# A change to a kernel

A Trainium2 kernel in Tile. Each change is traced through the code before it is run; then its result is given, and at the end why.

## The inputs

From the reference program:

~~~python
kernel_name = 'mk_conv_preact_d2_conv_nhwc32_4b165c'
def setup_inputs(seed: int = 0):
    np.random.seed(seed)
    _w = jnp.asarray
    def _rec_inputs():
        import jax
        import jax.numpy as jnp
        _gk = jax.random.key(seed)
        x = -0.0002928 + 1 * jax.random.normal(jax.random.fold_in(_gk, 1), (16, 256, 32, 32), jnp.float32)
        return x
    x = _rec_inputs()
    def _L0_conv_setup():
        import jax, jax.numpy as jnp
        import numpy as np
        B, C, W, H = (16, 256, 32, 32)
        HEADS = 4
        key = jax.random.key(seed)
        ks = jax.random.split(key, 9)
        d = C // HEADS
        return {'x': jax.random.normal(ks[0], (B, C, W, H), jnp.float32), 'Wq': jax.random.normal(ks[1], (C, C), jnp.float32) * 0.05, 'bq': jax.random.normal(ks[2], (C,), jnp.float32) * 0.05, 'Wk': jax.random.normal(ks[3], (C, C), jnp.float32) * 0.05, 'bk': jax.random.normal(ks[4], (C,), jnp.float32) * 0.05, 'Wv': jax.random.normal(ks[5], (C, C), jnp.float32) * 0.05, 'bv': jax.random.normal(ks[6], (C,), jnp.float32) * 0.05, 'rel_h': jax.random.normal(ks[7], (1, HEADS, d, 1, H), jnp.float32), 'rel_w': jax.random.normal(ks[8], (1, HEADS, d, W, 1), jnp.float32)}
    _L0_conv_all = _L0_conv_setup()
    _L0_conv_in = {k: v for k, v in _L0_conv_all.items() if k in ('Wq', 'bq', 'Wk', 'bk', 'Wv', 'bv', 'rel_h', 'rel_w', )}
    del _L0_conv_all
    def _L1_conv_setup():
        import jax, jax.numpy as jnp
        import numpy as np
        B, C, W, H = (16, 256, 32, 32)
        HEADS = 4
        key = jax.random.key(seed)
        ks = jax.random.split(key, 9)
        d = C // HEADS
        return {'x': jax.random.normal(ks[0], (B, C, W, H), jnp.float32), 'Wq': jax.random.normal(ks[1], (C, C), jnp.float32) * 0.05, 'bq': jax.random.normal(ks[2], (C,), jnp.float32) * 0.05, 'Wk': jax.random.normal(ks[3], (C, C), jnp.float32) * 0.05, 'bk': jax.random.normal(ks[4], (C,), jnp.float32) * 0.05, 'Wv': jax.random.normal(ks[5], (C, C), jnp.float32) * 0.05, 'bv': jax.random.normal(ks[6], (C,), jnp.float32) * 0.05, 'rel_h': jax.random.normal(ks[7], (1, HEADS, d, 1, H), jnp.float32), 'rel_w': jax.random.normal(ks[8], (1, HEADS, d, W, 1), jnp.float32)}
    _L1_conv_all = _L1_conv_setup()
    _L1_conv_in = {k: v for k, v in _L1_conv_all.items() if k in ('Wq', 'bq', 'Wk', 'bk', 'Wv', 'bv', 'rel_h', 'rel_w', )}
    del _L1_conv_all
    return {
        "x": x,
        "L0_conv_Wq": _L0_conv_in["Wq"],
        "L0_conv_bq": _L0_conv_in["bq"],
        "L0_conv_Wk": _L0_conv_in["Wk"],
        "L0_conv_bk": _L0_conv_in["bk"],
        "L0_conv_Wv": _L0_conv_in["Wv"],
        "L0_conv_bv": _L0_conv_in["bv"],
        "L0_conv_rel_h": _L0_conv_in["rel_h"],
        "L0_conv_rel_w": _L0_conv_in["rel_w"],
        "L1_conv_Wq": _L1_conv_in["Wq"],
        "L1_conv_bq": _L1_conv_in["bq"],
        "L1_conv_Wk": _L1_conv_in["Wk"],
        "L1_conv_bk": _L1_conv_in["bk"],
        "L1_conv_Wv": _L1_conv_in["Wv"],
        "L1_conv_bv": _L1_conv_in["bv"],
        "L1_conv_rel_h": _L1_conv_in["rel_h"],
        "L1_conv_rel_w": _L1_conv_in["rel_w"],
    }
~~~

## The kernel

This version passes the check below. Parts that the changes do not touch are left out, as marked.

~~~python
from contextlib import ExitStack
from itertools import chain
import concourse.bass as bass
import concourse.tile as tile
from concourse import mybir
from concourse.masks import make_identity
from concourse._compat import with_exitstack
F32 = mybir.dt.float32
F32R = mybir.dt.float32r
I32 = mybir.dt.int32
AF = mybir.ActivationFunctionType
ALU = mybir.AluOpType
AX = mybir.AxisListType
P = 128
HALF = 512
G = 16
EPS = 1e-5
SHIFT = 36.0
DEN_LO = 1e-22
DEN_HI = 1e24
class Shape:
    def __init__(self, x, layers):
        self.B, self.C, self.W, self.H = x.shape
        self.N = self.W * self.H
        self.NL = len(layers)
        self.HEADS = layers[0]["rel_h"].shape[1]
        self.D = self.C // self.HEADS
        self.CC = self.C // P
        self.NT = self.N // P
        self.NH = self.N // HALF
        self.GT = self.H // G
        self.COUNT = self.C * self.W * self.GT
        assert (self.D, self.CC, self.NT, self.NH, self.NL) == (64, 2, 8, 2, 2)
def flat(ap):
    return ap.rearrange("p w h -> p (w h)")
def rows(t, h):
    return t.rearrange("p c (w h) -> p (c w) h", h=h)
@with_exitstack
def fast_path(ctx, tc, sh, x, out, W, den_all):
    nc = tc.nc
    B, C, H, N, CC, NT, NH, D, GT = (
        sh.B, sh.C, sh.H, sh.N, sh.CC, sh.NT, sh.NH, sh.D, sh.GT
# ... lines 43 to 62 stand in the diff
        for cc in range(CC):
            nc.sync.dma_start(xt[b][:, cc, :], flat(x[b, cc * P : (cc + 1) * P]))
    units = [(b, 0) for b in range(3)]
    for b in range(3, B):
# ... lines 67 to 112 stand in the diff
        nc.gpsimd.tensor_tensor(shift, negs.pop(u), rstd, ALU.mult)
        rss[u] = (rstd, shift)
        xns[u] = gnpool.tile([P, CC, N], F32, tag="gn", name=f"xn_{u}")
    def norm_apply(u, gs):
        rstd, shift = rss[u]
        for g in gs:
            nc.scalar.activation(
                grouped(xns[u], g),
                grouped(xt[units[u][0]], g),
                AF.Identity,
# ... lines 123 to 147 stand in the diff
                    stop=(cc == CC - 1),
# ... lines 149 to 190 stand in the diff
        if g == 0:
            vts[u] = vpool.tile([P, NT, C], F32, tag="v", name=f"v_{u}")
        pv = psum2(f"pv_{u}_{g}").rearrange("p a (b c) -> p (a b) c", c=C)
        for i in range(4):
            t = 4 * g + i
            for cc in range(CC):
                nc.tensor.matmul(
                    pv[:, i, :],
                    xns[u][:, cc, t * P : (t + 1) * P],
                    W.wv[l][:, cc, :],
                    start=(cc == 0 and i % 2 == 0),
                    stop=(cc == CC - 1 and i % 2 == 1),
                    skip_group_check=True,
                )
        def out_of_psum():
            nc.scalar.copy(vts[u][:, 4 * g : 4 * g + 4, :], pv)
        return out_of_psum
# ... lines 208 to 216 stand in the diff
            ab[:, :, H + half * XH : H + (half + 1) * XH]
            .unsqueeze(3)
            .to_broadcast([P, 2, XH, H]),
            ALU.add,
        )
# ... lines 222 to 246 stand in the diff
    def add_up(blk, j):
        u, pr, half = blk
        if j == 0:
            return
        if j == 1:
            accs[blk] = apool.tile([P, 2, HALF], F32, tag="acc", name=f"acc_{u}_{pr}_{half}")
# ... lines 253 to 302 stand in the diff
        xs = xt[b][:, pr, half * HALF : (half + 1) * HALF]
        o = outs.pop(blk)
        nc.vector.tensor_tensor(o, o, rdens.pop(blk), ALU.mult)
        nc.vector.scalar_tensor_tensor(xs, o, W.bv[l][:, pr : pr + 1], xs, ALU.add, ALU.add)
        if l == NL - 1 and half == NH - 1:
            nc.sync.dma_start(flat(out[b, pr * P : (pr + 1) * P]), xt[b][:, pr, :])
    blocks = [(u, pr, half) for u in range(NU) for pr in range(CC) for half in range(NH)]
    for n, blk in enumerate(blocks):
# ... lines 311 to 394 stand in the diff
    nc = tc.nc
    C, H, N, CC, NT, NH, D, GT, HEADS = (
        sh.C, sh.H, sh.N, sh.CC, sh.NT, sh.NH, sh.D, sh.GT, sh.HEADS
    )
    one = ctx.enter_context(tc.tile_pool(name="g_one", bufs=1))
    gn = ctx.enter_context(tc.tile_pool(name="g_gn", bufs=2))
    work = ctx.enter_context(tc.tile_pool(name="g_work", bufs=2))
    pp = ctx.enter_context(tc.tile_pool(name="g_p", bufs=5))
    ps2 = ctx.enter_context(tc.tile_pool(name="g_ps", bufs=2, space=bass.MemoryType.PSUM))
    ps1 = ctx.enter_context(tc.tile_pool(name="g_pt", bufs=2, space=bass.MemoryType.PSUM))
    pso = ctx.enter_context(tc.tile_pool(name="g_po", bufs=2, space=bass.MemoryType.PSUM))
    rel = []
    for l, lw in enumerate(layers):
        rel_l = one.tile([P, CC, N], F32, tag=f"rel{l}", name=f"g_rel{l}")
        for hd in range(HEADS):
            r0, pr = (hd % 2) * D, hd // 2
            rh = work.tile([P, H], F32, tag="rh", name=f"g_rh{l}{hd}")
            rw = work.tile([P, sh.W], F32, tag="rw", name=f"g_rw{l}{hd}")
            nc.sync.dma_start(rh[r0 : r0 + D], lw["rel_h"][0, hd].rearrange("d x y -> d (x y)"))
            nc.sync.dma_start(rw[r0 : r0 + D], lw["rel_w"][0, hd].rearrange("d x y -> d (x y)"))
            nc.vector.tensor_tensor(
                rel_l[r0 : r0 + D, pr, :].rearrange("p (w y) -> p w y", y=H),
                rh[r0 : r0 + D].unsqueeze(1).to_broadcast([D, sh.W, H]),
                rw[r0 : r0 + D].unsqueeze(2).to_broadcast([D, sh.W, H]),
                ALU.add,
            )
        rel.append(rel_l)
    def group_mean(src, name):
        red = work.tile([P, CC, G], F32, tag="red", name=f"g_red{name}")
        for cc in range(CC):
            nc.vector.tensor_reduce(
                red[:, cc, :],
                src[:, cc, :].rearrange("p (w g t) -> p g w t", g=G, t=GT),
                AX.XY,
                ALU.add,
            )
        pm = ps1.tile([P, HALF], F32, tag="t", name=f"g_pm{name}")
        for cc in range(CC):
            nc.tensor.matmul(
                pm[:, :G], W.avg, red[:, cc, :], start=(cc == 0), stop=(cc == CC - 1)
            )
        return pm[:, :G].unsqueeze(2).to_broadcast([P, G, GT])
    def per_column(t):
        return t.unsqueeze(1).to_broadcast([P, CC * sh.W, H])
    def layer(xb, l):
        pm = group_mean(xb, f"m{l}")
        mean = work.tile([P, H], F32, tag="mean", name=f"g_mean{l}")
        nc.vector.tensor_copy(mean.rearrange("p (g t) -> p g t", t=GT), pm)
        xc = gn.tile([P, CC, N], F32, tag="gn", name=f"g_xc{l}")
        nc.gpsimd.tensor_tensor(rows(xc, H), rows(xb, H), per_column(mean), ALU.subtract)
        sq = gn.tile([P, CC, N], F32, tag="gn", name=f"g_sq{l}")
        nc.gpsimd.tensor_tensor(sq, xc, xc, ALU.mult)
        pv = group_mean(sq, f"v{l}")
        var = work.tile([P, H], F32, tag="var", name=f"g_var{l}")
        nc.vector.tensor_scalar(
            var.rearrange("p (g t) -> p g t", t=GT), pv, EPS, None, ALU.add
        )
        rstd = work.tile([P, H], F32, tag="rstd", name=f"g_rstd{l}")
        nc.gpsimd.tensor_tensor(rstd, var, W.mhalf, ALU.pow)
        nc.gpsimd.tensor_tensor(rows(xc, H), rows(xc, H), per_column(rstd), ALU.mult)
        vt = one.tile([P, NT, C], F32, tag="v", name=f"g_v{l}")
        for t in range(NT):
            pt = ps1.tile([P, HALF], F32, tag="t", name=f"g_pv{l}{t}")
            for cc in range(CC):
                nc.tensor.matmul(
                    pt[:, :C],
                    xc[:, cc, t * P : (t + 1) * P],
                    W.wv[l][:, cc, :],
                    start=(cc == 0),
                    stop=(cc == CC - 1),
                )
            nc.scalar.copy(vt[:, t, :], pt[:, :C])
        kq = {}
        for pr in range(CC):
            for which, w, bias in (("k", W.wk, W.bk), ("q", W.wq, W.bq)):
                pk = ps2.tile([P, NH, HALF], F32, tag="s", name=f"g_p{which}{l}{pr}")
                for nh in range(NH):
                    for cc in range(CC):
                        nc.tensor.matmul(
                            pk[:, nh, :],
                            w[l][:, cc, pr * P : (pr + 1) * P],
                            xc[:, cc, nh * HALF : (nh + 1) * HALF],
# ... lines 477 to 479 left out
                t = one.tile([P, N], F32, tag=f"{which}{pr}", name=f"g_{which}{l}{pr}")
                nc.scalar.activation(
                    t.rearrange("p (a n) -> p a n", a=NH),
                    pk,
                    AF.Identity,
                    bias=bias[l][:, pr : pr + 1],
                )
                kq[which, pr] = t
        for hd in range(HEADS):
            for half in range(NH):
                block(xb, l, hd, half, kq, vt)
    def block(xb, l, hd, half, kq, vt):
        r0, pr = (hd % 2) * D, hd // 2
        rs = slice(r0, r0 + D)
        name = f"{l}_{hd}_{half}"
        ps_ = []
        for s in range(HALF // P):
            i0 = half * HALF + s * P
            ps = ps2.tile([P, NH, HALF], F32, tag="s", name=f"g_ps{name}_{s}")
            for nh in range(NH):
                jc = slice(nh * HALF, (nh + 1) * HALF)
                nc.tensor.matmul(
                    ps[:, nh, :], kq["q", pr][rs, i0 : i0 + P], kq["k", pr][rs, jc],
                    start=True, stop=False,
                )
                nc.tensor.matmul(
                    ps[:, nh, :], rel[l][rs, pr, i0 : i0 + P], kq["q", pr][rs, jc],
                    start=False, stop=True,
                )
            nmax = work.tile([P, 1], F32, tag="nmax", name=f"g_nmax{name}_{s}")
            nc.vector.tensor_reduce(nmax, ps, AX.XY, ALU.max, negate=True)
            p = pp.tile([P, N], F32, tag="p", name=f"g_p{name}_{s}")
            den = work.tile([P, 1], F32, tag="den", name=f"g_den{name}_{s}")
            nc.scalar.activation(
                p.rearrange("p (a n) -> p a n", a=NH), ps, AF.Exp, bias=nmax, accum_out=den
            )
            rden = work.tile([P, 1], F32, tag="rden", name=f"g_rden{name}_{s}")
            nc.vector.reciprocal(rden, den)
            nc.vector.tensor_scalar(p, p, rden, None, ALU.mult)
            ps_.append(p)
        po = pso.tile([P, HALF], F32, tag="o", name=f"g_po{name}")
        for j in range(NT):
            pt = ps1.tile([P, HALF], F32, tag="t", name=f"g_pt{name}_{j}")
            for s, p in enumerate(ps_):
                nc.tensor.transpose(
                    pt[:, s * P : (s + 1) * P], p[:, j * P : (j + 1) * P], W.ident
                )
            at = work.tile([P, HALF], F32, tag="at", name=f"g_at{name}_{j}")
            nc.vector.tensor_copy(at, pt)
            nc.tensor.matmul(
                po,
                vt[:, j, pr * P : (pr + 1) * P],
                at,
                start=(j == 0),
                stop=(j == NT - 1),
            )
        xs = xb[rs, pr, half * HALF : (half + 1) * HALF]
        nc.vector.scalar_tensor_tensor(
            xs, po[rs, :], W.bv[l][rs, pr : pr + 1], xs, ALU.add, ALU.add
        )
    with tc.For_i(0, sh.B, 1) as b:
        xb = one.tile([P, CC, N], F32, tag="x", name="g_x")
        for cc in range(CC):
            nc.sync.dma_start(
                xb[:, cc, :],
                x[bass.ds(b, 1), cc * P : (cc + 1) * P].rearrange("o p w h -> p (o w h)"),
            )
        for l in range(sh.NL):
            layer(xb, l)
        for cc in range(CC):
            nc.sync.dma_start(
                out[bass.ds(b, 1), cc * P : (cc + 1) * P].rearrange("o p w h -> p (o w h)"),
                xb[:, cc, :],
            )
class Weights:
    pass
@with_exitstack
def load_weights(ctx, tc, sh, layers, const):
    nc = tc.nc
    C, N, CC, D, HEADS, H = sh.C, sh.N, sh.CC, sh.D, sh.HEADS, sh.H
    stage = ctx.enter_context(tc.tile_pool(name="w_stage", bufs=3))
    psum = ctx.enter_context(tc.tile_pool(name="w_psum", bufs=2, space=bass.MemoryType.PSUM))
    W = Weights()
    W.ident = const.tile([P, P], F32, tag="ident", name="ident")
    make_identity(nc, W.ident)
    W.avg = const.tile([P, P], F32, tag="avg", name="avg")
    nc.vector.memset(W.avg, 1.0 / sh.COUNT)
    W.ones = const.tile([P, P], F32, tag="ones", name="ones")
    nc.vector.memset(W.ones, 1.0)
    W.mhalf = const.tile([P, H], F32, tag="mhalf", name="mhalf")
    nc.vector.memset(W.mhalf, -0.5)
    W.shift = const.tile([P, 1], F32, tag="shift", name="shift")
# ... lines 572 to 585 stand in the diff
            wn = stage.tile([P, CC, C], F32, tag="wn", name=f"wn{li}{name}")
            nc.sync.dma_start(wn, lw[name].rearrange("(oc p) c -> p oc c", p=P))
            w = const.tile([P, CC, C], F32, tag=f"{name}{li}", name=f"{name}{li}")
            pw = psum.tile([P, CC, C], F32, tag="pw", name=f"pw{li}{name}")
            for cc in range(CC):
                for oc in range(CC):
                    nc.tensor.transpose(
                        pw[:, cc, oc * P : (oc + 1) * P],
                        wn[:, oc, cc * P : (cc + 1) * P],
                        W.ident,
                    )
            nc.vector.tensor_copy(w, pw)
            into.append(w)
        for name, into in (("bq", W.bq), ("bk", W.bk), ("bv", W.bv)):
            t = const.tile([P, CC], F32, tag=f"{name}{li}", name=f"{name}{li}")
            nc.sync.dma_start(t, lw[name].rearrange("(cc p) -> p cc", p=P))
            into.append(t)
        rel = const.tile([P, CC, P], F32, tag=f"rel{li}", name=f"rel{li}")
        nc.vector.memset(rel, 0.0)
        for hd in range(HEADS):
            r0, pr = (hd % 2) * D, hd // 2
            nc.sync.dma_start(
                rel[r0 : r0 + D, pr, r0 : r0 + H],
                lw["rel_h"][0, hd].rearrange("d x y -> d (x y)"),
            )
            nc.sync.dma_start(
                rel[r0 : r0 + D, pr, r0 + H : r0 + H + sh.W],
                lw["rel_w"][0, hd].rearrange("d x y -> d (x y)"),
            )
        W.rel.append(rel)
    return W
@with_exitstack
def kernel_body(
    ctx: ExitStack,
    tc: tile.TileContext,
    x: bass.AP,
    layers: list,
    out: bass.AP,
):
    nc = tc.nc
    sh = Shape(x, layers)
    const = ctx.enter_context(tc.tile_pool(name="const", bufs=1))
    nblk = sh.NL * sh.B * sh.CC * sh.NH
    den_all = const.tile([P, nblk, 8], F32, tag="den_all", name="den_all")
    W = load_weights(tc, sh, layers, const)
    with tc.manual_schedule():
        fast_path(tc, sh, x, out, W, den_all)
    with ExitStack() as s:
        pool = s.enter_context(tc.tile_pool(name="chk", bufs=1))
        psum = s.enter_context(
            tc.tile_pool(name="chk_ps", bufs=1, space=bass.MemoryType.PSUM)
        )
        flatden = den_all.rearrange("p n e -> p (n e)")
        low = pool.tile([P, nblk * 8], F32, tag="low", name="low")
        nc.vector.tensor_scalar(low, flatden, DEN_LO, None, ALU.is_ge)
        good = pool.tile([P, nblk * 8], F32, tag="good", name="good")
        nc.vector.scalar_tensor_tensor(good, flatden, DEN_HI, low, ALU.is_le, ALU.mult)
        cnt = pool.tile([P, 1], F32, tag="cnt", name="cnt")
        nc.vector.tensor_reduce(cnt, good, AX.X, ALU.min)
        pc = psum.tile([P, 1], F32, tag="pc", name="pc")
        nc.tensor.matmul(pc[0:1, :], cnt, W.ones[:, 0:1], start=True, stop=True)
        flag = const.tile([1, 1], I32, tag="flag", name="flag")
        nc.vector.tensor_copy(flag, pc[0:1, :])
    ok = nc.values_load(flag[0:1, 0:1], min_val=0, max_val=P)
    with tc.If(ok < P):
        general_path(tc, sh, x, layers, out, W)
_PARTS = ["Wq", "bq", "Wk", "bk", "Wv", "bv", "rel_h", "rel_w"]
def kernel(**inputs):
    import numpy as _np
    import concourse.bacc as _bacc
    import concourse.tile as _tile
    from concourse import mybir as _mybir
    from concourse.bass_utils import run_bass_kernel_spmd as _run
    nc = _bacc.Bacc("TRN2", target_bir_lowering=False, num_devices=1)
    arrays = {}
    def given(name):
        a = _np.ascontiguousarray(inputs[name])
        arrays[f"in_{name}_dram"] = a
        return nc.dram_tensor(
            f"in_{name}_dram", a.shape, _mybir.dt.from_np(a.dtype), kind="ExternalInput"
# ... lines 666 to 673 left out
~~~

## The check

Each version is built for the chip and then run in the instruction-level simulator with its race detector on. The run must end, and the outputs must be finite and agree with the reference within bounds. A version can fail by a data race, a semaphore race, a deadlock, NaN or inf, wrong values, a read of memory that it has not written, or a refusal by the build. The simulator fills memory that was never written with NaN and refuses most reads of bytes that still belong to an earlier tile. Tile gives a tile its slot at its first write; tiles of one tag take their slots in the order in which the code first writes them, while other ready work may be reordered; a deadlock over slots is found when the kernel is built.

## Change 1, to the kernel above

~~~diff
--- before.py
+++ after.py
@@ -43,20 +43,19 @@
     )
     NL = sh.NL
     Q = NT // 2
-    SEEDED = Q - 1
     XH = HALF // H
-    xpool = ctx.enter_context(tc.tile_pool(name="xpool", bufs=4))
+    xpool = ctx.enter_context(tc.tile_pool(name="xpool", bufs=5))
     gnpool = ctx.enter_context(tc.tile_pool(name="gnpool", bufs=2))
     small = ctx.enter_context(tc.tile_pool(name="small", bufs=2))
     kqpool = ctx.enter_context(tc.tile_pool(name="kqpool", bufs=2))
     vpool = ctx.enter_context(tc.tile_pool(name="vpool", bufs=2))
     ppool = ctx.enter_context(tc.tile_pool(name="ppool", bufs=12))
-    apool = ctx.enter_context(tc.tile_pool(name="apool", bufs=2))
+    apool = ctx.enter_context(tc.tile_pool(name="apool", bufs=3))
     fpool = ctx.enter_context(tc.tile_pool(name="fpool", bufs=2))
+    opool = ctx.enter_context(tc.tile_pool(name="opool", bufs=4))
     dpool = ctx.enter_context(tc.tile_pool(name="dpool", bufs=2, space=bass.MemoryType.DRAM))
     ps_s = ctx.enter_context(tc.tile_pool(name="ps_s", bufs=3, space=bass.MemoryType.PSUM))
     ps_o = ctx.enter_context(tc.tile_pool(name="ps_o", bufs=1, space=bass.MemoryType.PSUM))
-    ps_m = ctx.enter_context(tc.tile_pool(name="ps_m", bufs=1, space=bass.MemoryType.PSUM))
     xt = {}
     def load_x(b):
         xt[b] = xpool.tile([P, CC, N], F32, tag="x", name=f"x_{b}")
@@ -67,46 +66,41 @@
         units += [(b - 3, 1), (b, 0)]
     units += [(b, 1) for b in range(B - 3, B)]
     NU = len(units)
-    ks, qs, abt, abh, abl, vts, xns = {}, {}, {}, {}, {}, {}, {}
+    ks, qs, abt, vts, xns = {}, {}, {}, {}, {}
     def psum2(name):
         return ps_s.tile([P, 2, HALF], F32, tag="s", name=name)
+    def psum_out(name):
+        return ps_o.tile([P, 2, HALF], F32, tag="o", name=name)
     reds, negs, sums, rss = {}, {}, {}, {}
     def grouped(t, g):
         return t.rearrange("p c (w g t) -> p g (c w) t", g=G, t=GT)[:, g]
-    def norm_sum(u, cc):
-        if cc == 0:
-            reds[u] = small.tile([P, CC, G], F32, tag="red", name=f"red_{u}")
-        nc.vector.tensor_reduce(
-            reds[u][:, cc, :],
-            xt[units[u][0]][:, cc, :].rearrange("p (w g t) -> p g w t", g=G, t=GT),
-            AX.XY,
-            ALU.add,
+    def of_group(u, g, func, into, **bias):
+        junk = small.tile([P, CC * sh.W, GT], F32, tag="junk", name=f"junk_{u}_{g}")
+        nc.scalar.activation(
+            junk, grouped(xt[units[u][0]], g), func, accum_out=into[:, g : g + 1], **bias
         )
-    def norm_mean(u):
-        red = reds.pop(u)
-        pm = ps_m.tile([P, HALF], F32, tag="m", name=f"pm_{u}")
-        for cc in range(CC):
+    def norm_sums(u, gs):
+        if u not in reds:
+            reds[u] = small.tile([P, G], F32, tag="red", name=f"red_{u}")
+        for g in gs:
+            of_group(u, g, AF.Identity, reds[u])
+    def mean_of_rows(pm, red):
+        for h in range(2):
             nc.tensor.matmul(
-                pm[:, :G], W.avg, red[:, cc, :], start=(cc == 0), stop=(cc == CC - 1)
-            )
+                pm[h * D : (h + 1) * D, :], W.avg[:, :D], red, start=True, stop=True
+            )
+    def norm_mean(u, pm):
+        mean_of_rows(pm, reds.pop(u))
         negs[u] = small.tile([P, G], F32, tag="neg", name=f"neg_{u}")
-        nc.scalar.mul(negs[u], pm[:, :G], -1.0)
+        nc.scalar.mul(negs[u], pm, -1.0)
         sums[u] = small.tile([P, G], F32, tag="sum", name=f"sum_{u}")
     def norm_squares(u, gs):
         for g in gs:
-            junk = small.tile([P, CC * sh.W, GT], F32, tag="junk", name=f"junk_{u}_{g}")
-            nc.scalar.activation(
-                junk,
-                grouped(xt[units[u][0]], g),
-                AF.Square,
-                bias=negs[u][:, g : g + 1],
-                accum_out=sums[u][:, g : g + 1],
-            )
-    def norm_var(u):
-        pm = ps_m.tile([P, HALF], F32, tag="m", name=f"pv_{u}")
-        nc.tensor.matmul(pm[:, :G], W.avg, sums.pop(u), start=True, stop=True)
+            of_group(u, g, AF.Square, sums[u], bias=negs[u][:, g : g + 1])
+    def norm_var(u, pm):
+        mean_of_rows(pm, sums.pop(u))
         var = small.tile([P, G], F32, tag="var", name=f"var_{u}")
-        nc.scalar.activation(var, pm[:, :G], AF.Identity, bias=W.eps)
+        nc.scalar.activation(var, pm, AF.Identity, bias=W.eps)
         rstd = small.tile([P, G], F32, tag="rstd", name=f"rstd_{u}")
         nc.gpsimd.tensor_tensor(rstd, var, W.mhalf[:, :G], ALU.pow)
         shift = small.tile([P, G], F32, tag="nshift", name=f"nshift_{u}")
@@ -123,25 +117,14 @@
                 bias=shift[:, g : g + 1],
                 scale=rstd[:, g : g + 1],
             )
-    class Banks:
-        def __init__(self, name, of_scores):
-            if of_scores:
-                self.both = psum2(name)
-                self.bank = [self.both[:, a, :] for a in range(2)]
-            else:
-                self.both = None
-                self.bank = [
-                    ps_m.tile([P, HALF], F32, tag="m", name=f"{name}_m"),
-                    ps_o.tile([P, HALF], F32, tag="o", name=f"{name}_o"),
-                ]
-    def project(u, pr, which, of_scores):
+    def project(u, pr, which, banks=psum2):
         l = units[u][1]
         w, bias = (W.wk, W.bk) if which == "k" else (W.wq, W.bq)
-        pk = Banks(f"p{which}_{u}_{pr}", of_scores)
+        pk = banks(f"p{which}_{u}_{pr}")
         for nh in range(NH):
             for cc in range(CC):
                 nc.tensor.matmul(
-                    pk.bank[nh],
+                    pk[:, nh, :],
                     w[l][:, cc, pr * P : (pr + 1) * P],
                     xns[u][:, cc, nh * HALF : (nh + 1) * HALF],
                     start=(cc == 0),
@@ -149,42 +132,26 @@
                 )
         def out_of_psum():
             t = kqpool.tile([P, N], F32, tag=which, name=f"{which}_{u}_{pr}")
-            halves = t.rearrange("p (a n) -> p a n", a=NH)
-            b = bias[l][:, pr : pr + 1]
-            if of_scores:
-                nc.scalar.activation(halves, pk.both, AF.Identity, bias=b)
-            else:
-                for nh in range(NH):
-                    nc.scalar.activation(halves[:, nh, :], pk.bank[nh], AF.Identity, bias=b)
+            nc.scalar.activation(
+                t.rearrange("p (a n) -> p a n", a=NH), pk, AF.Identity, bias=bias[l][:, pr : pr + 1]
+            )
             (ks if which == "k" else qs)[u, pr] = t
         return out_of_psum
     def positions(u, pr):
         l = units[u][1]
-        pa = Banks(f"pa_{u}_{pr}", False)
-        q = qs[u, pr]
+        pa = psum2(f"pa_{u}_{pr}").rearrange("p a (e r) -> p (a e) r", r=P)
         for j in range(NT):
-            at, e = divmod(j, Q)
-            o = pa.bank[at][:, e * P : (e + 1) * P]
-            chunk = q[:, j * P : (j + 1) * P]
-            rel = W.rel[l][:, pr, :]
-            a, b = (chunk, rel) if e < SEEDED else (rel, chunk)
-            nc.tensor.matmul(o, a, b, start=True, stop=True)
+            nc.tensor.matmul(
+                pa[:, j, :],
+                qs[u, pr][:, j * P : (j + 1) * P],
+                W.rel[l][:, pr, :],
+                start=(j % Q == 0),
+                stop=(j % Q == Q - 1),
+                skip_group_check=True,
+            )
         def out_of_psum():
-            t = kqpool.tile([P, 2, SEEDED * P], F32, tag="abt", name=f"abt_{u}_{pr}")
-            hi = kqpool.tile([P, 2, P], F32R, tag="hi", name=f"hi_{u}_{pr}")
-            lo = kqpool.tile([P, 2, P], F32R, tag="lo", name=f"lo_{u}_{pr}")
-            for at in range(2):
-                last = pa.bank[at][:, SEEDED * P :]
-                nc.scalar.copy(t[:, at, :], pa.bank[at][:, : SEEDED * P])
-                nc.scalar.copy(hi[:, at, :], last)
-            abt[u, pr], abh[u, pr], abl[u, pr] = t, hi, lo
-            def low_half():
-                for at in range(2):
-                    last = pa.bank[at][:, SEEDED * P :]
-                    nc.vector.tensor_tensor(
-                        lo[:, at, :], last, hi.bitcast(F32)[:, at, :], ALU.subtract
-                    )
-            return low_half
+            abt[u, pr] = kqpool.tile([P, NT, P], F32, tag="abt", name=f"abt_{u}_{pr}")
+            nc.scalar.copy(abt[u, pr], pa)
         return out_of_psum
     def values(u, g):
         l = units[u][1]
@@ -208,9 +175,8 @@
     seeds, probs, accs, outs = {}, {}, {}, {}
     def seed(blk, j):
         u, pr, half = blk
-        ps = psum2(f"ps_{u}_{pr}_{half}_{j}")
-        at, e = divmod(j, Q)
-        ab = abt[u, pr][:, at, e * P : (e + 1) * P].rearrange("p (h r) -> p h r", h=2)
+        ps = (psum_out if j in (Q - 1, Q) else psum2)(f"ps_{u}_{pr}_{half}_{j}")
+        ab = abt[u, pr][:, j, :].rearrange("p (h r) -> p h r", h=2)
         nc.vector.tensor_tensor(
             ps.rearrange("p h (w y) -> p h w y", y=H),
             ab[:, :, :H].unsqueeze(2).to_broadcast([P, 2, XH, H]),
@@ -222,25 +188,17 @@
         seeds[blk, j] = ps
     def scores(blk, j):
         u, pr, half = blk
-        ps = seeds.pop((blk, j), None)
-        seeded = ps is not None
-        if not seeded:
-            ps = psum2(f"ps_{u}_{pr}_{half}_{j}")
-        jc = slice(j * P, (j + 1) * P)
-        ic = slice(half * HALF, (half + 1) * HALF)
-        hs = [slice(0, D), slice(D, P)]
+        ps = seeds.pop((blk, j))
         for h in range(2):
+            hs = slice(h * D, (h + 1) * D)
             nc.tensor.matmul(
-                ps[:, h, :], ks[u, pr][hs[h], jc], qs[u, pr][hs[h], ic],
-                start=not seeded, stop=seeded, skip_group_check=seeded,
-            )
-        if not seeded:
-            for part, last in ((abh, False), (abl, True)):
-                for h in range(2):
-                    nc.tensor.matmul(
-                        ps[:, h, :], part[u, pr][hs[h], j // Q, :], W.pick[hs[h], ic],
-                        start=False, stop=last,
-                    )
+                ps[:, h, :],
+                ks[u, pr][hs, j * P : (j + 1) * P],
+                qs[u, pr][hs, half * HALF : (half + 1) * HALF],
+                start=False,
+                stop=True,
+                skip_group_check=True,
+            )
         p = ppool.tile([P, 2, HALF], F32, tag="p", name=f"p_{u}_{pr}_{half}_{j}")
         nc.scalar.activation(p, ps, AF.Exp, bias=W.shift)
         probs[blk, j] = p
@@ -253,50 +211,58 @@
             nc.vector.tensor_tensor(accs[blk], probs[blk, 0], probs[blk, 1], ALU.add)
         else:
             nc.vector.tensor_tensor(accs[blk], accs[blk], probs[blk, j], ALU.add)
-    pos = {}
-    def attend(blk, js):
+    def attend(blk, po, js):
         u, pr, half = blk
-        if js[0] == 0:
-            pos[blk] = ps_o.tile([P, HALF], F32, tag="o", name=f"po_{u}_{pr}_{half}")
         for j in js:
-            p = probs.pop((blk, j))
+            p = probs[blk, j]
             for h in range(2):
                 c0 = pr * P + h * D
                 nc.tensor.matmul(
-                    pos[blk][h * D : (h + 1) * D, :],
+                    po[h * D : (h + 1) * D, :],
                     vts[u][:, j, c0 : c0 + D],
                     p[:, h, :],
                     start=(j == 0),
                     stop=(j == NT - 1),
                 )
-    def sums_of_p(blk):
+    index, rdens, dens = {}, {}, {}
+    def take_out(blk, po):
         u, pr, half = blk
-        name = f"{u}_{pr}_{half}"
-        pd = ps_m.tile([P, HALF], F32, tag="m", name=f"pd_{name}")
-        acc = accs.pop(blk)
-        for h in range(2):
-            nc.tensor.matmul(
-                pd[h * D : (h + 1) * D, :], W.ones[:, :D], acc[:, h, :], start=True, stop=True
-            )
-        outs[blk] = fpool.tile([P, HALF], F32, tag="ou", name=f"ou_{name}")
-        nc.scalar.copy(outs[blk], pos.pop(blk))
-        den = fpool.tile([P, HALF], F32, tag="den", name=f"den_{name}")
+        outs[blk] = opool.tile([P, HALF], F32, tag="ou", name=f"ou_{u}_{pr}_{half}")
+        nc.scalar.copy(outs[blk], po)
+    def sums_of_p(two, pd):
+        R = P // 4
+        for x, blk in enumerate(two):
+            acc = accs.pop(blk)
+            for h in range(2):
+                r0 = (2 * x + h) * R
+                nc.tensor.matmul(
+                    pd[r0 : r0 + R, :], W.ones[:, :R], acc[:, h, :],
+                    start=True, stop=True, tile_position=(0, r0),
+                )
+    def take_sums_out(two, pd):
+        u, pr, _ = two[0]
+        R = P // 4
+        den = fpool.tile([P, HALF], F32, tag="den", name=f"den_{u}_{pr}")
         nc.scalar.copy(den, pd)
-        for h in range(2):
-            nc.sync.dma_start(den_all[h * D : (h + 1) * D, index[blk], :], den[h * D : h * D + 1, :])
-    index, rdens = {}, {}
-    def reciprocals(blk):
-        u, pr, half = blk
-        name = f"{u}_{pr}_{half}"
-        r8 = fpool.tile([P, 8], F32, tag="r8", name=f"r8_{name}")
-        nc.vector.reciprocal(r8, den_all[:, index[blk], :])
-        rd = dpool.tile([2, HALF], F32, tag="rd", name=f"rd_{name}")
-        nc.sync.dma_start(rd.rearrange("h (a b) -> (h a) b", b=8), r8)
-        rdens[blk] = fpool.tile([P, HALF], F32, tag="rden", name=f"rden_{name}")
-        for h in range(2):
-            nc.sync.dma_start(
-                rdens[blk][h * D : (h + 1) * D, :], rd[h : h + 1, :].to_broadcast([D, HALF])
-            )
+        for x, blk in enumerate(two):
+            for h in range(2):
+                r0 = (2 * x + h) * R
+                nc.sync.dma_start(
+                    den_all[h * D : (h + 1) * D, index[blk], :], den[r0 : r0 + 1, :]
+                )
+    def reciprocals(two):
+        u, pr, _ = two[0]
+        n = index[two[0]]
+        r8 = fpool.tile([P, 2, 8], F32, tag="r8", name=f"r8_{u}_{pr}")
+        nc.vector.reciprocal(r8, den_all[:, n : n + 2, :])
+        for x, blk in enumerate(two):
+            rd = dpool.tile([2, HALF], F32, tag="rd", name=f"rd_{u}_{pr}_{x}")
+            nc.sync.dma_start(rd.rearrange("h (a b) -> (h a) b", b=8), r8[:, x, :])
+            rdens[blk] = opool.tile([P, HALF], F32, tag="rden", name=f"rden_{u}_{pr}_{x}")
+            for h in range(2):
+                nc.sync.dma_start(
+                    rdens[blk][h * D : (h + 1) * D, :], rd[h : h + 1, :].to_broadcast([D, HALF])
+                )
     def finish(blk):
         u, pr, half = blk
         b, l = units[u]
@@ -311,84 +277,130 @@
         index[blk] = n
     BPU = CC * NH
     FIRST, SECOND = list(range(Q)), list(range(Q, NT))
+    GROUPS = (range(G // 2), range(G // 2, G))
     def nothing():
         return None
     def prepare(u, b):
         if b == 0:
-            return values(u, 1), project(u, 1, "q", False)
+            return values(u, 1), project(u, 1, "q")
         if b == 1:
-            return project(u, 1, "k", True), positions(u, 1)
-        if u + 1 == len(units):
+            return project(u, 1, "k"), positions(u, 1)
+        if u + 1 == NU:
             return nothing, nothing
         if b == 2:
-            return project(u + 1, 0, "q", True), project(u + 1, 0, "k", False)
+            return project(u + 1, 0, "q"), project(u + 1, 0, "k")
         return values(u + 1, 0), positions(u + 1, 0)
     def block(n):
         blk = blocks[n]
         u, b = divmod(n, BPU)
-        nxt = u + 1 < NU
-        new = [(blocks[n + 1], j) for j in FIRST[:SEEDED]] if n + 1 < len(blocks) else []
+        half = blk[2]
+        before = blocks[n - 2 : n] if half == 0 and n > 0 else None
+        after = blocks[n + 1] if n + 1 < len(blocks) else None
+        one, two = u + 1 < NU, u + 2 < NU
+        seed(blk, Q - 1)
+        if half == 1:
+            add_up(blocks[n - 1], NT - 1)
         for j in FIRST:
             scores(blk, j)
-        if b == 1 and u + 2 < NU and units[u + 2][0] not in xt:
-            load_x(units[u + 2][0])
-        if nxt and b == 0:
-            norm_mean(u + 1)
-        if nxt and b == 1:
-            norm_var(u + 1)
+        if b == 2 and u + 3 < NU and units[u + 3][0] not in xt:
+            load_x(units[u + 3][0])
         first, second = prepare(u, b)
-        if nxt and b == 0:
-            norm_squares(u + 1, range(G // 2))
+        if b == 0 and one:
+            norm_apply(u + 1, GROUPS[0])
+        if b == 1 and two:
+            norm_sums(u + 2, GROUPS[1])
+        if b >= 2 and two:
+            norm_squares(u + 2, GROUPS[b - 2])
         first()
+        second()
         add_up(blk, 1)
-        if n > 0:
-            reciprocals(blocks[n - 1])
+        if before:
+            reciprocals(before)
         seed(blk, Q)
         seed(blk, Q + 1)
         add_up(blk, 2)
         add_up(blk, 3)
         seed(blk, Q + 2)
-        low_half = second()
+        if before:
+            finish(before[0])
+        seed(blk, Q + 3)
+        if before:
+            finish(before[1])
         for j in SECOND:
             scores(blk, j)
-        if nxt and b == 0:
-            norm_squares(u + 1, range(G // 2, G))
-        if nxt and b == 1:
-            norm_apply(u + 1, range(G))
-        if low_half is not None:
-            low_half()
-        if n > 0:
-            finish(blocks[n - 1])
-        add_up(blk, Q)
-        add_up(blk, Q + 1)
-        for e in range(SEEDED):
-            if new:
-                seed(*new[e])
-            if e < SEEDED - 1:
-                add_up(blk, Q + 2 + e)
-        if u + 2 < NU and b >= 2:
-            norm_sum(u + 2, b - 2)
-        attend(blk, FIRST + SECOND)
-        sums_of_p(blk)
+        po = psum_out(f"po_{n}")
+        attend(blk, po[:, 0, :], FIRST)
+        if two and b == 1:
+            norm_mean(u + 2, po[:, 1, :G])
+        if two and b == 3:
+            norm_var(u + 2, po[:, 1, :G])
+        attend(blk, po[:, 0, :], SECOND)
+        if b == 0 and two:
+            norm_sums(u + 2, GROUPS[0])
+        if b == 1 and one:
+            norm_apply(u + 1, GROUPS[1])
+        take_out(blk, po[:, 0, :])
+        add_up(blk, 4)
+        add_up(blk, 5)
+        if after:
+            seed(after, 0)
+        add_up(blk, 6)
+        if after:
+            seed(after, 1)
+        if half == 1:
+            add_up(blk, 7)
+        if after:
+            seed(after, 2)
+        if half == 1:
+            sums_of_p(blocks[n - 1 : n + 1], po[:, 1, :])
+            take_sums_out(blocks[n - 1 : n + 1], po[:, 1, :])
     for b in range(3):
         load_x(b)
-    for cc in range(CC):
-        norm_sum(0, cc)
-    norm_mean(0)
-    norm_squares(0, range(G))
-    norm_var(0)
-    norm_apply(0, range(G))
-    project(0, 0, "q", True)()
-    positions(0, 0)()()
-    project(0, 0, "k", True)()
+    def by_group(t):
+        return t.rearrange("p c (w g t) -> p (c w) g t", g=G, t=GT)
+    def spread(t):
+        return t.unsqueeze(1).unsqueeze(3).to_broadcast([P, CC * sh.W, G, GT])
+    def reduced(src, name):
+        red = small.tile([P, CC, G], F32, tag=name, name=name)
+        for cc in range(CC):
+            nc.vector.tensor_reduce(
+                red[:, cc, :],
+                src[:, cc, :].rearrange("p (w g t) -> p g w t", g=G, t=GT),
+                AX.XY,
+                ALU.add,
+            )
+        return red
+    def mean_of(pm, red):
+        for cc in range(CC):
+            nc.tensor.matmul(pm, W.avg, red[:, cc, :], start=(cc == 0), stop=(cc == CC - 1))
+    pm0, pm1 = psum2("pm_0"), psum_out("pm_1")
+    mean_of(pm0[:, 0, :G], reduced(xt[0], "first_red"))
+    neg = small.tile([P, G], F32, tag="first_neg", name="first_neg")
+    nc.scalar.mul(neg, pm0[:, 0, :G], -1.0)
+    sq = gnpool.tile([P, CC, N], F32, tag="gn", name="first_sq")
+    xns[0] = gnpool.tile([P, CC, N], F32, tag="gn", name="xn_0")
+    nc.vector.tensor_tensor(by_group(xns[0]), by_group(xt[0]), spread(neg), ALU.add)
+    nc.vector.tensor_tensor(sq, xns[0], xns[0], ALU.mult)
+    norm_sums(1, range(G))
+    norm_mean(1, pm1[:, 0, :G])
+    mean_of(pm0[:, 1, :G], reduced(sq, "first_sums"))
+    var = small.tile([P, G], F32, tag="first_var", name="first_var")
+    nc.vector.tensor_scalar(var, pm0[:, 1, :G], EPS, None, ALU.add)
+    rstd = small.tile([P, G], F32, tag="first_rstd", name="first_rstd")
+    nc.gpsimd.tensor_tensor(rstd, var, W.mhalf[:, :G], ALU.pow)
+    nc.vector.tensor_tensor(by_group(xns[0]), by_group(xns[0]), spread(rstd), ALU.mult)
+    norm_squares(1, range(G))
+    project(0, 0, "q")()
+    positions(0, 0)()
+    norm_var(1, pm1[:, 1, :G])
+    project(0, 0, "k", psum_out)()
     values(0, 0)()
-    for e in range(SEEDED):
-        seed(blocks[0], e)
-    for cc in range(CC):
-        norm_sum(1, cc)
+    for j in range(Q - 1):
+        seed(blocks[0], j)
     for n in range(len(blocks)):
         block(n)
-    reciprocals(blocks[-1])
+    reciprocals(blocks[-2:])
+    finish(blocks[-2])
     finish(blocks[-1])
 @with_exitstack
 def general_path(ctx, tc, sh, x, layers, out, W):
@@ -572,14 +584,6 @@
     nc.vector.memset(W.shift, -SHIFT)
     W.eps = const.tile([P, 1], F32, tag="eps", name="eps")
     nc.vector.memset(W.eps, EPS)
-    W.pick = const.tile([P, N], F32R, tag="pick", name="pick")
-    for r0 in range(0, P, 32):
-        eye = W.ident[r0 : r0 + 32, r0 : r0 + 32]
-        dim = 1 if (r0 // 32) % 2 == 0 else 2
-        nc.vector.tensor_copy(
-            W.pick[r0 : r0 + 32, :].rearrange("p (w y) -> p w y", y=H),
-            eye.unsqueeze(dim).to_broadcast([32, sh.W, H]),
-        )
     W.wk, W.wq, W.wv, W.bk, W.bq, W.bv, W.rel = [], [], [], [], [], [], []
     for li, lw in enumerate(layers):
         for name, into in (("Wq", W.wq), ("Wk", W.wk), ("Wv", W.wv)):
~~~

### Trace

1. Hunks in order.
- Pools: `SEEDED` goes; `xpool` 4 to 5, `apool` 2 to 3, new `opool` of 4, `ps_m` removed.
- Norms: sums move to ACT (`of_group`); means go to a passed `pm` through `mean_of_rows`.
- `Banks` goes; `project` takes `banks`; `positions` uses one `psum2` and fills `abt` [P, 8, 128].
- `seed`/`scores`: every score tile is seeded; j = 3 and 4 use `psum_out`.
- `attend`, `take_out`: work per block; `sums_of_p`, `take_sums_out`, `reciprocals`: work per pair of halves, with 32-row sums.
- `prepare`/`block`: new order; norms two units ahead; `finish` one pair late.
- Prologue: unit 0 normalised on DVE, unit 1's statistics taken on ACT. Epilogue: last pair.
- `W.pick` goes.

2. Space. PSUM: `ps_s` 3 x 2 banks plus `ps_o` 1 x 2 banks is 8, exactly the 8 of a partition. SBUF per partition: x 40960, gn 16384, kq 3 x 8192 = 24576, v 16384, p 49152, acc 12288, den and r8 4224, opool 16384, const about 20156, small about 2700. That is about 203,200 bytes, against about 212,992 usable. It fits.

3. Do accumulating matmuls onto DVE-written seeds find their bits set? The Trainium skill's PSUM page says a matmul without first_mm adds only where the bit is set, and that first_mm clears the whole bank in the written quadrants. `ps_s` tiles: projections write both banks in full. `values` starts only at `i % 2 == 0`, and the second 256 columns overwrite and set. `positions` starts at j = 0 and 4 and covers all four 128-column pieces. Seeded scores write every column. Only `pm0` leaves bits set on 16 columns. It is followed in tag order by q, pa and pv before any seed; its last read is the `var` tensor_scalar. Taking slots in turn gives pm0 = 0, q = 1, pa = 2, pv = 0, then seeds 1, 2, 0, all with full bits.

4. The same question for `ps_o`. `norm_mean` and `norm_var` write `po[:, 1, :G]`, clearing the other 496 columns' bits. They occur at b = 1 and b = 3, where half is 1, and `sums_of_p` then writes 512 columns with start=True in rows 0, 32, 64, 96 of the same bank. Bank 0 is covered by both halves of `attend`. At half 0, bank 1 is untouched and keeps set bits. In the prologue `pm1` narrows both banks, but `project(0, 0, "k", psum_out)()` fills both before `seed(blk, Q - 1)`. Bits are complete at each seed.

5. `ps_o` has one slot. Order in a block: seed 3, seed 4, po, next seed 3. Seed 4 waits for exp 3. Po's first matmul waits for exp 4. The next seed 3 waits for `take_out` and, at half 1, `take_sums_out`, both on ACT in the earlier block. `sums_of_p` waits for add 7, which DVE issues before that next seed. No wait points forward.

6. `ps_s` in a block: seeds 0..2 hold all three; prepare's two tiles take what exp 0 and exp 1 free; seed 5 takes exp 2's; seeds 6 and 7 take what `first()` and `second()` free. Those copies stand on ACT ahead of the second exps and depend on PE work already issued. The next block's seeds 0..2 follow exps 5, 6, 7. The cycle closes cleanly.

7. `gnpool` has two slots. Is `xn_1` blocked in block 0? First writes are `xns[0]`, then `sq`, then `xn_1` through `norm_apply(1, GROUPS[0])`. A strict turn by first write would give `xn_1` the slot of `xns[0]`, which PE reads until block 1: a cycle. But slots come from a free pool, and `sq` is last read by `reduced(sq, "first_sums")` in the prologue, so that slot is the free one. Afterwards `xn_{u+2}` is first written in unit u+1, after `project(u, 1, "k")` finished reading `xn_u`.

8. p tiles, 12 slots. Block n+1's p0..3 reuse block n-1's p4..7. When n-1 is a half 0, its add 7 is issued in block n after `seed(blk, Q - 1)`, so it is done in time. P4..7 reuse block n's p0..3, whose adds and attend precede. Each half 0 receives adds 1..6 then 7; each half 1 receives 1..7. Three accs cover a pair plus the next. Keeping `probs` entries unpopped is only a dictionary matter; releases follow accessors.

9. Norm pipeline against residual writes. `norm_sums(u + 2, GROUPS[0])` runs at b = 0. Nearest repeat of a batch is three units (0 to 3, 28 to 31), so it reads what unit u-1 produced. Unit u-1's pr 1 is finished at that b = 0 by `finish(before[0])` and `finish(before[1])`, both written before `norm_sums`; pr 0 was finished at b = 2 of u-1. The read sees the updated x. Means follow at b = 1, squares at b = 2 and 3, variance at b = 3, apply in unit u+1's b = 0 and 1, projections at b = 2. Unit 1 gets its statistics in the prologue; unit 2 enters at u = 0.

10. x slots. Batch 5 loads at u = 5, b = 2 and needs batch 0's slot; batch 0 ends in unit 3 and its output DMA is issued at u = 4, b = 0. Batch 3 loads at u = 1, b = 2 and is first read at u = 2. Both orders hold.

11. q, k, abt: two slots each. q[u,1] is written at b = 0, k[u,1] and abt[u,1] at b = 1, q and k of u+1 at b = 2, abt[u+1,0] at b = 3. Each predecessor's last score or seed was issued in an earlier block. `seed(after, 0)` at b = 1 and b = 3 finds its `abt` already assigned by `second()`.

12. Denominators. `W.ones[:, :R]` is [128, 32] and the output starts at 0/32/64/96, matching `tile_position=(0, r0)`; the TensorE page allows column tiles there. Row `(2x + h) * 32` goes to `den_all[h*64.., index]`; `r8[:, x, :]` in (h a) b order gives back [2, 512]. The inner `x` is local to its function. `ou` and `rden` have four slots for two pairs.

13. Prologue shapes: `by_group` is [P, 64, 16, 2] and `spread` matches. Variance is the mean of centred squares plus EPS, to the power -0.5. Names from `Banks`, `W.pick`, `abh` and `pos` have no printed reader left.

14. Weighing: nothing followed through to a fault. The riskiest access is accumulation onto DVE seeds in the shared `ps_o` banks, closed by `sums_of_p` rewriting all four quadrants after each narrow `pm`; next is `xn_1`'s slot, closed by `sq` being the released one. The forecast is a pass.

Verdict before the run: it passes the check (chance of passing: 82 in 100).

### Result

The version passed the check. It also gave the right result on a Trainium2 chip.

## Why change 1 passed

A near version deadlocked:

~~~text
DeadlockException: Deadlock detected!
Tile x_4_2182 (needed by I-2183, InstDMACopy from kernel.py::63) is waiting for a slot of tag 'x' of pool 'xpool' (bufs=4); all of that tag's slots are held by x_0_205, x_1_208, x_2_211, x_3_1143.
If the tiles on a line above must be live at the same time, raise bufs= for their tag or give some of them another tag.
  line 674, in kernel: with _tile.TileContext(nc) as tc:
~~~

From that version to this one:

~~~diff
--- before.py
+++ after.py
@@ -45,5 +45,5 @@
     Q = NT // 2
     XH = HALF // H
-    xpool = ctx.enter_context(tc.tile_pool(name="xpool", bufs=4))
+    xpool = ctx.enter_context(tc.tile_pool(name="xpool", bufs=5))
     gnpool = ctx.enter_context(tc.tile_pool(name="gnpool", bufs=2))
     small = ctx.enter_context(tc.tile_pool(name="small", bufs=2))
~~~

The change starts each load a unit earlier in the look-ahead. The line `if b == 2 and u + 3 < NU and units[u + 3][0] not in xt` loads batch 4 (unit 6) at u = 3, b = 2. Unit 3 is batch 0's second layer. Its last residual write, and the output DMA that frees `x_0`, come from `finish` at u = 4, b = 0.

With `bufs=4` that is the message. `x_4` waits for tag 'x' while `x_0` to `x_3` hold every slot. `x_0` is freed only by instructions written after the waiting load. The load is on `nc.sync`, as are the later denominator and output DMAs, so the queue likely closes the cycle; the message names only the waiting tile and its holders.

`bufs=5` is the line that keeps it right: `x_4` takes the fifth slot. In general batch k, from 3 on, loads at u = 2k-5, b = 2, and batch k-5 ends at u = 2k-6, b = 0, which is earlier. Batch k-4 ends only at u = 2k-4, which is too late.

The kernel before the change was protected with four slots by its later load, `if b == 1 and u + 2 < NU`. There `x_4` loads at u = 4, b = 1, after `finish(blocks[n - 1])` at b = 0.

The rule, that under `tc.manual_schedule()` a slot must not be freed only by work that stands behind the load that needs it on the load's queue, or that depends on such work, comes from the code's order and the message. The chip run given is right.

The trace in hindsight. The forecast was right. Step 10 decided it: batch 5 loads at u = 5, b = 2, after `x_0` was released at u = 4, b = 0. It did not count batch 4, which needs the fifth slot at u = 3, b = 2, and the closing step ranked other risks higher.



Step 3's "Taking slots in turn" and step 7's free-pool slot for `xn_1` rested on the builder's choice, which no printed line fixes. The pass settles that step 7's cycle does not arise, and that the seeded accumulations came out right in the simulator; the chip run settles the latter on the chip.

To carry over. When a change moves a load further ahead under `tc.manual_schedule()`, find for the first load beyond the pool's slots the written position of the last use of the tile it must replace; if that use comes after the load on the load's queue, or depends on work that does, grow `bufs` by the extra live tile or issue the load later.
